# Top-p graph mixing kernel: adjacency propagation and attention sharing PSUM banks across the two pairs of a group

A Trainium2 kernel in raw Bass, reviewed for correctness before it was run.

## The reference

~~~python
import numpy as np
import jax
import jax.numpy as jnp
def _softmax(x, axis=-1):
    return jax.nn.softmax(x, axis=axis)
def _gelu(x):
    return jax.nn.gelu(x, approximate=True)
def _silu(x):
    return jax.nn.silu(x)
def _sigmoid(x):
    return jax.nn.sigmoid(x)
def _layernorm(x, axis=-1, eps=1e-05):
    m = jnp.mean(x, axis=axis, keepdims=True)
    v = jnp.var(x, axis=axis, keepdims=True)
    return (x - m) / jnp.sqrt(v + eps)
def _scatter_add(tgt, idx, src, axis=0):
    return tgt.at[idx].add(src)
def _segment_sum(src, seg, n):
    return jax.ops.segment_sum(src, seg, n)
kernel_name = 'mk_adj_preln_d1_adj_r2_6f37b6'
def setup_inputs(seed: int=0):
    np.random.seed(seed)
    _w = jnp.asarray
    def _rec_inputs():
        import jax
        import jax.numpy as jnp
        _gk = jax.random.key(seed)
        x = -0.0005207 + 1.001 * jax.random.normal(jax.random.fold_in(_gk, 1), (4096, 128), jnp.float32)
        _a = jax.random.bernoulli(jax.random.fold_in(_gk, 2), 0.000976562, (4096, 4096))
        _a = jnp.logical_or(_a, jnp.swapaxes(_a, -1, -2))
        _a = jnp.logical_or(_a, jnp.eye(4096, dtype=bool))
        _af = _a.astype(jnp.float32)
        _af = _af * jax.random.uniform(jax.random.fold_in(_gk, 3), (4096, 4096), jnp.float32, 0.05, 1)
        adj = _af
        return (x, adj)
    x, adj = _rec_inputs()
    def _L0_gnn_setup():
        import jax, jax.numpy as jnp
        import numpy as np
        D_IN = 128
        D_ATTN = 64
        STEPS = 2
        TOP_P = 0.9
        TAU = 1.0
        LN_EPS = 1e-05
        N_NODES = 4096
        def _top_p_attention(X, W1, W2, W3):
            q = X @ W1.T @ W2.T
            k = X @ W3.T
            logits = q @ k.T / TAU
            probs = jax.nn.softmax(logits, axis=-1)
            idx = jnp.argsort(-probs, axis=-1)
            sp = jnp.take_along_axis(probs, idx, axis=-1)
            cs = jnp.cumsum(sp, axis=-1)
            keep_sorted = cs - sp < TOP_P
            rows = jnp.arange(probs.shape[0])[:, None]
            mask = jnp.zeros(probs.shape, dtype=bool).at[rows, idx].set(keep_sorted)
            A = probs * mask
            return A / jnp.maximum(A.sum(-1, keepdims=True), 1e-12)
        key = jax.random.key(seed)
        ks = jax.random.split(key, 8)
        N, d, da, steps = (N_NODES, D_IN, D_ATTN, STEPS)
        X = jax.random.normal(ks[0], (N, d), dtype=jnp.float32)
        S = jax.random.uniform(ks[1], (N, N), dtype=jnp.float32)
        W1 = jax.random.normal(ks[2], (da, d), dtype=jnp.float32) / np.sqrt(d)
        W2 = jax.random.normal(ks[3], (da, da), dtype=jnp.float32) / np.sqrt(da)
        W3 = jax.random.normal(ks[4], (da, d), dtype=jnp.float32) / np.sqrt(d)
        U1 = jax.random.normal(ks[5], (steps, d, d), dtype=jnp.float32) / np.sqrt(d)
        U2 = jax.random.normal(ks[6], (steps, d, d), dtype=jnp.float32) / np.sqrt(d)
        ln_g = jnp.ones((d,), dtype=jnp.float32)
        ln_b = jnp.zeros((d,), dtype=jnp.float32)
        return {'X': X, 'S': S, 'W1': W1, 'W2': W2, 'W3': W3, 'U1': U1, 'U2': U2, 'ln_g': ln_g, 'ln_b': ln_b}
    _L0_gnn_all = _L0_gnn_setup()
    _L0_gnn_in = {k: v for k, v in _L0_gnn_all.items() if k in ('W1', 'W2', 'W3', 'U1', 'U2', 'ln_g', 'ln_b')}
    del _L0_gnn_all
    return {'x': x, 'adj': adj, 'L0_gnn_W1': _L0_gnn_in['W1'], 'L0_gnn_W2': _L0_gnn_in['W2'], 'L0_gnn_W3': _L0_gnn_in['W3'], 'L0_gnn_U1': _L0_gnn_in['U1'], 'L0_gnn_U2': _L0_gnn_in['U2'], 'L0_gnn_ln_g': _L0_gnn_in['ln_g'], 'L0_gnn_ln_b': _L0_gnn_in['ln_b']}
def reference(x, adj, L0_gnn_W1, L0_gnn_W2, L0_gnn_W3, L0_gnn_U1, L0_gnn_U2, L0_gnn_ln_g, L0_gnn_ln_b):
    import jax
    import jax.numpy as jnp
    def _L0_gnn_ref(X, S, W1, W2, W3, U1, U2, ln_g, ln_b):
        import jax, jax.numpy as jnp
        import numpy as np
        D_IN = 128
        D_ATTN = 64
        STEPS = 2
        TOP_P = 0.9
        TAU = 1.0
        LN_EPS = 1e-05
        N_NODES = 4096
        def _top_p_attention(X, W1, W2, W3):
            q = X @ W1.T @ W2.T
            k = X @ W3.T
            logits = q @ k.T / TAU
            probs = jax.nn.softmax(logits, axis=-1)
            idx = jnp.argsort(-probs, axis=-1)
            sp = jnp.take_along_axis(probs, idx, axis=-1)
            cs = jnp.cumsum(sp, axis=-1)
            keep_sorted = cs - sp < TOP_P
            rows = jnp.arange(probs.shape[0])[:, None]
            mask = jnp.zeros(probs.shape, dtype=bool).at[rows, idx].set(keep_sorted)
            A = probs * mask
            return A / jnp.maximum(A.sum(-1, keepdims=True), 1e-12)
        N = X.shape[0]
        R = S + jnp.eye(N, dtype=X.dtype)
        R = R / R.sum(-1, keepdims=True)
        Z = jnp.zeros_like(X)
        Xf = X
        Xa = X
        for n in range(STEPS):
            A = _top_p_attention(Xa, W1, W2, W3)
            Xf = R @ Xf
            Xa = A @ Xa
            Z = Z + Xf @ U1[n].T + Xa @ U2[n].T
        h = X + Z
        mu = h.mean(-1, keepdims=True)
        var = jnp.mean((h - mu) ** 2, axis=-1, keepdims=True)
        return (h - mu) / jnp.sqrt(var + LN_EPS) * ln_g + ln_b
    h = jnp.maximum(_layernorm(x, axis=-1), 0.0)
    x = x + _L0_gnn_ref(h, adj, L0_gnn_W1, L0_gnn_W2, L0_gnn_W3, L0_gnn_U1, L0_gnn_U2, L0_gnn_ln_g, L0_gnn_ln_b)
    return x
_drawn_inputs = setup_inputs
def setup_inputs(seed=0):
    import zlib
    import numpy as np
    out = dict(_drawn_inputs(seed))
    spreads = {'L0_gnn_ln_g': (1.0, 0.2), 'L0_gnn_ln_b': (0.0, 0.1)}
    factors = {}
    for name, (base, spread) in spreads.items():
        noise = np.random.default_rng([zlib.crc32(name.encode()), seed]).standard_normal(out[name].shape)
        drawn = base * np.exp(spread * noise) if base else spread * noise
        out[name] = jnp.asarray(drawn.astype(out[name].dtype))
    for name, factor in factors.items():
        out[name] = (out[name] * factor).astype(out[name].dtype)
    return out
~~~

## The kernel before

This version failed with a data race:

~~~text
PsumBankConflict: PSUM bank conflict (core 0): DVE READ(pv) and the earlier PE WRITE(pv) both use PSUM bank 7, partitions 0-31, and nothing orders them: the earlier instruction is PE instruction #4088 and engine DVE is only synchronized with PE instructions through #4048. Two engines may not access one 2048-byte PSUM bank within the same 32-partition quadrant at the same time, reads included and whether or not their bytes overlap (here partitions 0-127 on PE and 0-127 on DVE): the bank is one single-ported RAM per partition and the hardware does not arbitrate. On trn2 the NEFF runs to completion and NRT reports TRAINIUM_NC_ERROR_TYPE_PSUM_COLLISION (NRT_EXEC_COMPLETED_WITH_ERR, code 1004), a colliding read can return corrupted data and a colliding Activation or DVE write is mostly dropped; measured for every pairing of a PE write, an Activation read or write and a DVE read or write in one block, clean across quadrants and across banks. Order the two with a semaphore wait, or put them on different banks. (neuron-cc's scheduler fences such pairs, in a pass concourse does not run; Tile serializes the accesses to each PSUM bank.)
Prior Instruction I-8887 :  PE Matmult out=[dt.float32@pv_set+264:[[512, 128], [1, 128]]] in=[dt.float32@xf_set+2944:[[4096, 128], [1, 128]], dt.float32@s_ring1_set+1920:[[2048, 128], [1, 128]]] start_tensor_calc=False stop_tensor_calc=False tile_size=(128, 128) tile_position=(0, 0)  update:S[s_used1]++1
[cut]
~~~

~~~python
import concourse.bass as bass
from concourse import mybir
from contextlib import ExitStack
def top_p_graph_mix(nc, x, adj_t, w1_t, w2_tt, w3_tt, u_t, gain, shift, ident_d, out, xf_rows):
    f32, f16, bf16, i32 = mybir.dt.float32, mybir.dt.float16, mybir.dt.bfloat16, mybir.dt.int32
    ALU, ACT, AX = mybir.AluOpType, mybir.ActivationFunctionType, mybir.AxisListType
    P = 128
    N, D = x.shape
    T = N // P
    PAIRS = T // 2
    GROUPS = T // 4
    STEPS = 2
    DE = D + 2
    CH = 1024
    NCH = N // CH
    SJ = 4
    NSC = T // 2 // SJ
    SEG = 256
    NSEG = N // SEG
    ROUNDS = 6
    NTOP = 8 * ROUNDS
    KQ = 10.0
    SHIFT = 13.0
    QS = 256.0
    LS = 1.0 / (QS * QS)
    TAIL = 0.1
    Z10 = 1.2815516
    B10 = 1.7549833
    LN_EPS = 1e-5
    LNR = 2.0 ** -8
    EPS_COLLAPSE = 1.0 + 2.0 ** -22
    with ExitStack() as ctx:
        def sb(name, shape, dt=f32):
            return ctx.enter_context(nc.sbuf_tensor(name, shape, dt))
        def sem(name):
            return ctx.enter_context(nc.semaphore(name))
        e = [[sb(f"e{k}{v}", [P, N]) for v in range(2)] for k in range(2)]
        pm = [sb(f"pm{v}", [P, N]) for v in range(2)]
        hE = sb("hE", [P, T * DE])
        xaE = sb("xaE", [P, T * DE])
        xf = sb("xf", [P, T * D])
        q16 = sb("q16", [P, N], f16)
        k_hi = sb("k_hi", [P, N], f16)
        k_lo = sb("k_lo", [P, N], f16)
        junk = sb("junk", [P, N], bf16)
        s_ring = [sb(f"s_ring{i}", [P, SJ * 512]) for i in range(2)]
        pt = [sb(f"pt{i}", [P, 512]) for i in range(2)]
        out_t = sb("out_t", [P, 512])
        q1s = out_t[0:64, :]
        ident = sb("ident", [P, P])
        ones = sb("ones", [P, NTOP])
        w1 = sb("w1", [P, 64])
        w2 = sb("w2", [64, P])
        w3 = sb("w3", [P, P])
        zf = sb("zf", [P, 512])
        qhi = zf[:].bitcast(f16)[:, 0:512]
        rinv = sb("rinv", [P, T])
        rs = sb("rs", [P, 8])
        mu_row = sb("mu_row", [P, T])
        ks = sb("ks", [P, 1])
        ks16 = sb("ks16", [P, 1], f16)
        st32 = sb("st32", [P, 4 * T])
        mx = sb("mx", [P, 2 * NCH])
        cand = sb("cand", [P, 2 * NSEG * 8])
        top = sb("top", [P, 2 * NTOP])
        pre = sb("pre", [P, 2 * NTOP])
        wn = sb("wn", [P, 2 * NTOP])
        sm = sb("sm", [P, 64])
        flag = sb("flag", [P, 32])
        flag_t = sb("flag_t", [P, 32])
        flag_i = sb("flag_i", [P, 2], i32)
        cst = sb("cst", [P, 16])
        stat = [{n: sb(f"st_{n}{k}", [P, 2]) for n in
                 ("negm", "mu", "z", "f", "g0", "g1", "g2", "nt", "hi", "q", "d",
                  "t0", "t1", "t2", "pw", "npw", "l0", "l1", "lo", "w", "bh", "kq", "bb", "it", "a", "b", "c")} for k in range(2)]
        lg = [ctx.enter_context(nc.psum_tensor(f"lg{i}", [P, CH], f32)) for i in range(2)]
        aux = [ctx.enter_context(nc.psum_tensor(f"aux{i}", [P, 512], f32)) for i in range(2)]
        sacc = ctx.enter_context(nc.psum_tensor("sacc", [P, 512], f32))
        pv = ctx.enter_context(nc.psum_tensor("pv", [P, 512], f32))
        RS = 264
        ld_x, ld_w = sem("ld_x"), sem("ld_w")
        consts = sem("consts")
        ln_a, ln_b, ln_c, ln_d = sem("ln_centred"), sem("ln_squares"), sem("ln_var"), sem("ln_rstd")
        h_ready = sem("h_ready")
        su_xt, su_xts, su_q1, su_q1s = sem("su_xt"), sem("su_xts"), sem("su_q1"), sem("su_q1s")
        su_qk, su_split, su_ks, su_mu, su_done = (sem("su_qk"), sem("su_split"), sem("su_ks"),
                                                  sem("su_mu"), sem("su_done"))
        s_loaded = [sem(f"s_loaded{i}") for i in range(2)]
        s_used = [sem(f"s_used{i}") for i in range(2)]
        l_ready, l_evac, neg_ready = sem("l_ready"), sem("l_evac"), sem("neg_ready")
        act_step, pool_t = sem("act_step"), sem("pool_t")
        masked, aux_ready, pt_ready, pt_used = sem("masked"), sem("aux_ready"), sem("pt_ready"), sem("pt_used")
        pv_read = sem("pv_read")
        s_scaled = sem("s_scaled")
        zf_stored = sem("zf_stored")
        ld_f, fin_tr, fin_ts, fin_z, fin_h, fin_out, stored, fin_free = (sem("ld_f"), sem("fin_tr"), sem("fin_ts"),
                                                               sem("fin_z"), sem("fin_h"), sem("fin_out"), sem("stored"), sem("fin_free"))
        def row_tile(buf, t, w=D):
            return buf[:, bass.ds(t * DE, w)]
        srcE = [hE, xaE]
        src_f = [hE, xf]
        fw = [DE, D]
        fin_src = e[0][1]
        x_fin = e[0][0]
        h2 = e[1][0]
        sq = e[1][1]
        FT = [pm[0][:, 512 * a:512 * (a + 1)] for a in range(4)]
        gsb, bsb = pm[1][:, 0:D], pm[1][:, D:2 * D]
        us = [pm[1][:, D * (2 + a):D * (3 + a)] for a in range(4)]
        def prop(m, w=D):
            return sacc[:, DE * m:DE * m + w] if m < 3 else pv[:, RS:RS + w]
        def by_tile(buf, n=T, w=D):
            return buf.rearrange("p (t d) -> p t d", d=w)
        block = ctx.enter_context(nc.Block())
        @block.sync
        def _(sp):
            sp.dma_start(by_tile(e[0][0][:]), x.rearrange("(t p) d -> p t d", p=P)).then_inc(ld_x, 16)
            for dst, src in ((w1, w1_t), (w2, w2_tt), (w3, w3_tt), (ident, ident_d)):
                sp.dma_start(dst[:], src).then_inc(ld_w, 16)
            for s in range(STEPS):
                def store(g):
                    sp.wait_ge(s_scaled, GROUPS + g + 1)
                    sp.dma_start(xf_rows[bass.ds(g, 1)].rearrange("g p n -> (g p) n"), zf[:]).then_inc(zf_stored, 16)
                def blocks(g, first=False):
                    for c in range(2 * NSC):
                        i = c % 2
                        if c == 2 and s == 1 and not (isinstance(g, int) and g == 0):
                            store(g - 1)
                        if not (first and c < 2):
                            sp.wait_ge(s_used[i], (s * GROUPS + g) * NSC + c // 2)
                        sp.dma_start(s_ring[i][:], adj_t[bass.ds(g, 1), c].rearrange("g p n -> (g p) n")
                                     ).then_inc(s_loaded[i], 16)
                blocks(0, s == 0)
                with sp.Fori(1, GROUPS) as g:
                    blocks(g)
                if s == 1:
                    store(GROUPS - 1)
            sp.wait_ge(fin_h, 1)
            sp.wait_ge(zf_stored, 16 * GROUPS)
            sp.dma_start(by_tile(x_fin[:]), x.rearrange("(t p) d -> p t d", p=P)).then_inc(ld_f, 16)
            sp.dma_start(fin_src[:].rearrange("p (g n) -> p g n", n=4 * D), xf_rows.rearrange("g p n -> p g n")).then_inc(ld_f, 16)
            for a in range(4):
                sp.dma_start(us[a], u_t[a]).then_inc(ld_f, 16)
            sp.dma_start(gsb, gain).then_inc(ld_f, 16)
            sp.dma_start(bsb, shift).then_inc(ld_f, 16)
            sp.wait_ge(fin_out, 1)
            sp.dma_start(out.rearrange("(t p) d -> p t d", p=P), by_tile(h2[:])).then_inc(stored, 16)
            sp.wait_ge(stored, 16)
        @block.gpsimd
        def _(pool):
            def op(ins):
                pool.drain()
            g_ = nc.gpsimd
            tt, ts = g_.tensor_tensor, g_.tensor_scalar
            for c, val in enumerate((0.5, 2.718281828459045, -1.0, -0.5, 1.0 / N, LNR, -LNR, float(N))):
                g_.memset(cst[:, 2 * c:2 * c + 2], val)
            pool.drain()
            HALF, EULER, NEG1, NEGH, R_N, POSR, NEGR, NUM = (cst[:, 2 * c:2 * c + 2] for c in range(8))
            def rstd(n):
                pool.wait_ge(ln_c, n + 1)
                v = st32[:, 2 * T:3 * T]
                op(ts(v, v, 1.0 / D, LN_EPS, ALU.mult, ALU.add))
                tt(v, v, NEGH[:, 0:1].broadcast_to([P, T]), ALU.pow).then_inc(ln_d, 1)
            def pair(s, pr, k):
                gp = s * PAIRS + pr
                m = {n: t_[:] for n, t_ in stat[k].items()}
                z, d, t0, t1, t2, q, a, b, c = (m[n] for n in ("z", "d", "t0", "t1", "t2", "q", "a", "b", "c"))
                def clip(o, src, lo, hi):
                    for v in range(2):
                        c_ = slice(v, v + 1)
                        ts(o[:, c_], src[:, c_], lo[:, c_], hi if isinstance(hi, float) else hi[:, c_], ALU.max, ALU.min)
                    pool.drain()
                pool.wait_ge(act_step, 4 * gp + 1)
                op(tt(a, z, R_N, ALU.mult))
                op(tt(b, a, NEGR, ALU.pow))
                op(tt(a, a, POSR, ALU.pow))
                op(tt(a, a, b, ALU.subtract))
                op(ts(b, m["mu"], 2.0 * LNR, None, ALU.mult))
                op(tt(a, a, b, ALU.subtract))
                op(ts(a, a, 1.0 / LNR, 1e-6, ALU.mult, ALU.max))
                op(tt(b, a, HALF, ALU.pow))
                op(tt(a, a, m["mu"], ALU.add))
                op(ts(c, b, -Z10, None, ALU.mult))
                op(tt(a, a, c, ALU.add))
                op(tt(t0, EULER, a, ALU.pow))
                op(ts(m["lo"], z, 1.01 * TAIL / N, None, ALU.mult))
                clip(t0, t0, m["lo"], 0.98)
                ts(m["nt"], t0, -1.0, None, ALU.mult).then_inc(pool_t, 1)
                op(ts(d, z, TAIL, None, ALU.mult))
                op(tt(c, d, NEG1, ALU.pow))
                op(ts(m["pw"], b, 1.0 / B10, None, ALU.mult))
                op(ts(m["npw"], b, -1.0 / B10, None, ALU.mult))
                op(tt(q, t0, t0, ALU.mult))
                op(tt(q, q, m["pw"], ALU.mult))
                pool.wait_ge(act_step, 4 * gp + 2)
                op(tt(b, m["g0"], NUM, ALU.add))
                op(tt(b, b, t0, ALU.mult))
                op(ts(b, b, 0.5, None, ALU.mult))
                op(tt(b, b, m["f"], ALU.add))
                op(tt(m["l0"], z, b, ALU.subtract))
                op(tt(b, c, m["l0"], ALU.mult))
                op(ts(b, b, 1e-6, None, ALU.max))
                op(tt(c, b, m["npw"], ALU.pow))
                op(ts(c, c, 0.25, 4.0, ALU.max, ALU.min))
                op(tt(t1, t0, c, ALU.mult))
                clip(t1, t1, m["lo"], 0.98)
                ts(m["nt"], t1, -1.0, None, ALU.mult).then_inc(pool_t, 1)
                op(ts(a, m["l0"], 1e-9, None, ALU.max))
                op(tt(a, a, NEG1, ALU.pow))
                op(tt(a, a, q, ALU.mult))
                op(ts(q, a, KQ, 2.0, ALU.mult, ALU.min))
                def before_count(ta, tb):
                    op(tt(m["w"], ta, tb, ALU.add))
                    op(ts(m["w"], m["w"], 0.25, None, ALU.mult))
                    op(tt(b, tb, ta, ALU.subtract))
                    op(ts(m["bh"], b, 0.5, None, ALU.mult))
                    op(ts(m["kq"], q, KQ, None, ALU.mult))
                    op(tt(b, b, b, ALU.mult))
                    op(tt(c, q, q, ALU.mult))
                    op(tt(m["bb"], b, c, ALU.add))
                    op(tt(m["it"], tb, NEG1, ALU.pow))
                    op(ts(b, tb, 0.6, None, ALU.mult))
                    op(ts(c, tb, 1.6, None, ALU.mult))
                def secant(tb, tc, la, lb, ga, gb):
                    op(tt(a, ga, gb, ALU.subtract))
                    op(tt(q, a, m["w"], ALU.mult))
                    op(tt(lb, la, q, ALU.add))
                    op(tt(a, a, m["bh"], ALU.mult))
                    op(tt(a, a, m["kq"], ALU.add))
                    op(tt(a, a, NEG1, ALU.pow))
                    op(tt(q, a, m["bb"], ALU.mult))
                    op(tt(a, q, m["it"], ALU.mult))
                    op(tt(tc, d, lb, ALU.subtract))
                    op(tt(a, a, tc, ALU.mult))
                    op(tt(tc, tb, a, ALU.add))
                    clip(tc, tc, b, c)
                    clip(tc, tc, m["lo"], 0.98)
                before_count(t0, t1)
                pool.wait_ge(act_step, 4 * gp + 3)
                secant(t1, t2, m["l0"], m["l1"], m["g0"], m["g1"])
                ts(m["nt"], t2, -1.0, None, ALU.mult).then_inc(pool_t, 1)
                op(ts(q, q, KQ, None, ALU.mult))
                before_count(t1, t2)
                pool.wait_ge(act_step, 4 * gp + 4)
                secant(t2, t0, m["l1"], m["l0"], m["g1"], m["g2"])
                op(ts(a, q, SHIFT, None, ALU.mult))
                op(tt(a, a, t0, ALU.add))
                op(ts(b, m["g2"], 40.0 - N, 2.0, ALU.is_le, ALU.mult))
                ts(q, q, KQ, None, ALU.mult)
                for v in range(2):
                    last = ts(m["hi"][:, v:v + 1], a[:, v:v + 1], b[:, v:v + 1], None, ALU.max)
                last.then_inc(pool_t, 1)
            rstd(0)
            for s in range(STEPS):
                def group(g):
                    for u in range(2):
                        pair(s, 2 * g + u, u)
                with pool.Fori(0, GROUPS) as g:
                    group(g)
            rstd(1)
            rstd(2)
        @block.scalar
        def _(act):
            a_ = nc.scalar.activation
            def squares(n, dst, src):
                act.wait_ge(ln_a, n + 1)
                a_(dst, src, ACT.Square).then_inc(ln_b, 1)
            def setup(s):
                for c in range(N // 512):
                    i = 8 * s + c
                    act.wait_ge(su_xt, i + 1)
                    if c >= 2:
                        act.wait_ge(su_qk, i - 1)
                    a_(pt[c % 2][:], aux[c % 2][:], ACT.Copy).then_inc(su_xts, 1)
                    act.wait_ge(su_q1, i + 1)
                    a_(q1s, sacc[0:64, :], ACT.Copy).then_inc(su_q1s, 1)
            def exp(s, pr, k, v):
                gp = s * PAIRS + pr
                m = stat[k]
                if v == 0:
                    act.wait_ge(neg_ready, gp + 1)
                last = a_(e[k][v][:], e[k][v][:], ACT.Exp, bias=m["negm"][:, v:v + 1], scale=LS,
                          accum_out=m["z"][:, v:v + 1])
                if v == 1:
                    last.then_inc(act_step, 1)
            def probe(s, pr, k, n, name, v, first=False, last=False):
                act.drain()
                if first:
                    act.wait_ge(pool_t, 4 * (s * PAIRS + pr) + n + 1)
                m = stat[k]
                i = a_(junk[:], e[k][v][:], ACT.Relu if name == "f" else ACT.Sign,
                       bias=m["nt"][:, v:v + 1], accum_out=m[name][:, v:v + 1])
                if last:
                    i.then_inc(act_step, 1)
            def transposed(s, pr, lo, hi):
                gp = s * PAIRS + pr
                for i in range(lo, hi):
                    idx = 16 * gp + i
                    act.wait_ge(aux_ready, idx + 1)
                    if s > 0 or i >= 2 or not isinstance(pr, int) or pr > 0:
                        act.wait_ge(pt_used, idx - 1)
                    a_(pt[i % 2][:], aux[i % 2][:], ACT.Copy).then_inc(pt_ready, 1)
            EARLY = 4
            def phase(s, p, k, before, after):
                exp(s, p, k, 0)
                if before:
                    transposed(s, p - 2, EARLY, EARLY + 3)
                exp(s, p, k, 1)
                if before:
                    transposed(s, p - 2, EARLY + 3, 16)
                probe(s, p, k, 0, "f", 0, first=True)
                probe(s, p, k, 0, "f", 1)
                probe(s, p, k, 0, "g0", 0)
                probe(s, p, k, 0, "g0", 1, last=True)
                probe(s, p, k, 1, "g1", 0, first=True)
                probe(s, p, k, 1, "g1", 1, last=True)
                probe(s, p, k, 2, "g2", 0, first=True)
                if after:
                    transposed(s, p - 1, 0, EARLY // 2)
                probe(s, p, k, 2, "g2", 1, last=True)
                if after:
                    transposed(s, p - 1, EARLY // 2, EARLY)
            squares(0, pm[0][:], e[0][0][:])
            for s in range(STEPS):
                setup(s)
                phase(s, 0, 0, False, False)
                phase(s, 1, 1, False, True)
                with act.Fori(1, GROUPS) as g:
                    phase(s, 2 * g, 0, True, True)
                    phase(s, 2 * g + 1, 1, True, True)
                transposed(s, PAIRS - 2, EARLY, 16)
                transposed(s, PAIRS - 1, 0, 16)
            squares(1, sq[:], h2[:])
            for g in range(GROUPS):
                for a in range(4):
                    i = 4 * g + a
                    act.wait_ge(fin_tr, i + 1)
                    if g > 0 and a == 0:
                        act.wait_ge(fin_z, g)
                    a_(FT[a], aux[a % 2][:], ACT.Copy).then_inc(fin_ts, 1)
            squares(2, sq[:], h2[:])
        @block.vector
        def _(dve):
            v_ = nc.vector
            B = "p t d -> p t d"
            def op(ins):
                dve.drain()
            def ln_centre(n, buf, w_out=None):
                b3 = by_tile(buf)
                mean = st32[:, 0:T]
                op(v_.tensor_reduce(mean, b3, AX.X, ALU.add))
                op(v_.tensor_scalar(mean, mean, 1.0 / D, None, ALU.mult))
                v_.tensor_tensor(b3, b3, mean.unsqueeze(2).broadcast_to([P, T, D]), ALU.subtract).then_inc(ln_a, 1)
            def ln_var(n, sqb):
                dve.wait_ge(ln_b, n + 1)
                v_.tensor_reduce(st32[:, 2 * T:3 * T], by_tile(sqb), AX.X, ALU.add).then_inc(ln_c, 1)
                dve.wait_ge(ln_d, n + 1)
            rstd_b = st32[:, 2 * T:3 * T].unsqueeze(2).broadcast_to([P, T, D])
            def relu_rows(dst3, src):
                v_.scalar_tensor_tensor(dst3, by_tile(src), 0.0, rstd_b, ALU.max, ALU.mult).then_inc(h_ready, 1)
            def split(s):
                for c in range(N // 512):
                    i = 8 * s + c
                    cols = slice(512 * c, 512 * (c + 1))
                    dve.wait_ge(su_qk, i + 1)
                    qp, kp = lg[c % 2][:, 0:512], lg[c % 2][:, 512:1024]
                    v_.tensor_scalar(qhi, qp, QS, None, ALU.mult)
                    op(v_.tensor_scalar(k_hi[:, cols], kp, QS, None, ALU.mult))
                    v_.tensor_copy(q16[0:64, cols], qhi[0:64, :])
                    v_.scalar_tensor_tensor(q16[64:128, cols], qp[64:128, :], QS, qhi[64:128, :], ALU.mult, ALU.subtract)
                    v_.scalar_tensor_tensor(k_lo[:, cols], kp, QS, k_hi[:, cols], ALU.mult, ALU.subtract
                                            ).then_inc(su_split, 1)
                    dve.drain()
                op(v_.tensor_reduce(ks[:], k_hi[:], AX.X, ALU.add))
                v_.tensor_scalar(ks16[:], ks[:], 1.0 / N, None, ALU.mult).then_inc(su_ks, 1)
                dve.wait_ge(su_mu, s + 1)
                v_.tensor_scalar(mu_row[:], sacc[:, 0:T], LS, None, ALU.mult).then_inc(su_done, 1)
                dve.drain()
            def evacuate(s, pr, k):
                gp = s * PAIRS + pr
                for v in range(2):
                    for c in range(NCH):
                        i = v * NCH + c
                        dve.wait_ge(l_ready, 2 * NCH * gp + i + 1)
                        v_.tensor_scalar(e[k][v][:, CH * c:CH * (c + 1)], lg[i % 2][:], 1.0, None, ALU.mult, ALU.max,
                                         accum_out=mx[:, i:i + 1]).then_inc(l_evac, 1)
                dve.drain()
                m = stat[k]
                op(v_.tensor_reduce(sm[:, 60:62], mx[:].rearrange("p (v c) -> p v c", c=NCH), AX.X, ALU.max))
                op(v_.tensor_scalar(m["negm"][:], sm[:, 60:62], -LS, None, ALU.mult))
                v_.tensor_tensor(m["mu"][:], mu_row[:, bass.ds(2 * pr, 2)], m["negm"][:], ALU.add).then_inc(neg_ready, 1)
                dve.drain()
            LH, V8, TC, OK, DONE, TS, LOB, HIB, HI, A1, A2, A3, PAR = (sm[:, 2 * i:2 * i + 2] for i in range(13))
            def window_masks(k):
                for v in range(2):
                    v_.scalar_tensor_tensor(pm[v][:], e[k][v][:], HI[:, v:v + 1], e[k][v][:], ALU.is_lt, ALU.mult,
                                            accum_out=LH[:, v:v + 1])
                dve.drain()
            def window_search(k):
                d = stat[k]["d"]
                c3 = cand[:].rearrange("p (v s m) -> p v s m", v=2, m=8)
                for v in range(2):
                    for sg in range(NSEG):
                        v_.max(c3[:, v, sg, :], pm[v][:, SEG * sg:SEG * (sg + 1)])
                dve.drain()
                v_.tensor_reduce(V8, c3[:, :, :, 7], AX.X, ALU.max)
                for r in range(ROUNDS):
                    for v in range(2):
                        v_.max(top[:, NTOP * v + 8 * r:NTOP * v + 8 * (r + 1)], cand[:, NSEG * 8 * v:NSEG * 8 * (v + 1)])
                    dve.drain()
                    if r < ROUNDS - 1:
                        for v in range(2):
                            cv = cand[:, NSEG * 8 * v:NSEG * 8 * (v + 1)]
                            v_.match_replace(cv, top[:, NTOP * v + 8 * r:NTOP * v + 8 * (r + 1)], cv, -1.0)
                        dve.drain()
                for v in range(2):
                    c = slice(NTOP * v, NTOP * (v + 1))
                    v_.tensor_tensor_scan(pre[:, c], ones[:], top[:, c], LH[:, v:v + 1], ALU.mult, ALU.subtract)
                dve.drain()
                for v in range(2):
                    c = slice(NTOP * v, NTOP * (v + 1))
                    v_.scalar_tensor_tensor(wn[:, c], pre[:, c], d[:, v:v + 1], top[:, c], ALU.is_le, ALU.mult)
                v_.tensor_tensor(A1, LH, d[:], ALU.is_gt)
                dve.drain()
                op(v_.tensor_reduce(TC, wn[:].rearrange("p (v c) -> p v c", v=2), AX.X, ALU.max))
                op(v_.tensor_tensor(A2, TC, V8, ALU.is_gt))
                op(v_.tensor_tensor(OK, A1, A2, ALU.mult))
            def open_rows(reg):
                op(v_.tensor_tensor(A2, DONE[:, 0:1].broadcast_to([P, 2]), DONE, ALU.mult))
                op(v_.tensor_scalar(flag[:, 0:1], A2[:, 1:2], 0.5, None, ALU.is_lt))
                op(v_.transpose(flag_t[:], flag[:]))
                op(v_.tensor_reduce(flag_t[:, 0:1], flag_t[:, 0:32], AX.X, ALU.max))
                for q in range(1, 4):
                    v_.tensor_copy(flag_t[0:1, q:q + 1], flag_t[32 * q:32 * q + 1, 0:1])
                dve.drain()
                op(v_.tensor_reduce(flag_i[0:1, 0:1], flag_t[0:1, 0:4], AX.X, ALU.max))
                dve.load(reg, flag_i[0:1, 0:1])
            def retry(k, reg):
                m = stat[k]
                d, q = m["d"][:], m["q"][:]
                op(v_.tensor_tensor(A1, LH, d, ALU.is_gt))
                op(v_.tensor_scalar(A2, A1, -4.0, 4.0, ALU.mult, ALU.add))
                op(v_.tensor_tensor(A2, A2, HI, ALU.add))
                op(v_.tensor_tensor(HIB, HIB, A2, ALU.min))
                op(v_.tensor_scalar(A1, A1, -1.0, 1.0, ALU.mult, ALU.add))
                op(v_.tensor_tensor(A1, A1, HI, ALU.mult))
                op(v_.tensor_tensor(LOB, LOB, A1, ALU.max))
                op(v_.reciprocal(A1, HI))
                op(v_.tensor_tensor(A2, d, LH, ALU.subtract))
                op(v_.tensor_tensor(A1, A1, A2, ALU.mult))
                op(v_.tensor_scalar(A1, A1, 1.0 / KQ, SHIFT / KQ, ALU.mult, ALU.add))
                op(v_.tensor_tensor(A1, A1, q, ALU.mult))
                op(v_.tensor_tensor(A1, A1, HI, ALU.add))
                op(v_.tensor_tensor(A2, LOB, HIB, ALU.add))
                op(v_.tensor_scalar(A2, A2, 0.5, None, ALU.mult))
                op(v_.tensor_scalar(PAR, PAR, -1.0, 1.0, ALU.mult, ALU.add))
                op(v_.tensor_tensor(A3, A1, LOB, ALU.is_gt))
                op(v_.tensor_tensor(A3, A3, PAR, ALU.mult))
                op(v_.tensor_tensor(OK, A1, HIB, ALU.is_lt))
                op(v_.tensor_tensor(A3, A3, OK, ALU.mult))
                op(v_.tensor_tensor(A1, A1, A2, ALU.subtract))
                op(v_.tensor_tensor(A1, A1, A3, ALU.mult))
                op(v_.tensor_tensor(HI, A1, A2, ALU.add))
                window_masks(k)
                window_search(k)
                settle()
                op(v_.scalar_tensor_tensor(A1, LOB, EPS_COLLAPSE, HIB, ALU.mult, ALU.is_ge))
                op(v_.tensor_scalar(A2, DONE, -1.0, 1.0, ALU.mult, ALU.add))
                op(v_.tensor_tensor(A1, A1, A2, ALU.mult))
                op(v_.tensor_tensor(A2, A1, LOB, ALU.mult))
                op(v_.tensor_tensor(TS, TS, A2, ALU.add))
                op(v_.tensor_tensor(DONE, DONE, A1, ALU.add))
                open_rows(reg)
            def settle():
                op(v_.tensor_scalar(A1, DONE, -1.0, 1.0, ALU.mult, ALU.add))
                op(v_.tensor_tensor(A1, A1, OK, ALU.mult))
                op(v_.tensor_tensor(A2, A1, TC, ALU.mult))
                op(v_.tensor_tensor(TS, TS, A2, ALU.add))
                op(v_.tensor_tensor(DONE, DONE, A1, ALU.add))
            def attended(s, pr, u):
                gp = s * PAIRS + pr
                dve.wait_ge(pt_used, 16 * gp + 16)
                dst = xaE if s == 0 else hE
                for v in range(2):
                    v_.reciprocal(sm[:, 40 + v:41 + v], pv[:, DE * v + D:DE * v + D + 1])
                dve.drain()
                for v in range(2):
                    last = v_.tensor_scalar(row_tile(dst, 2 * pr + v), pv[:, DE * v:DE * v + D], sm[:, 40 + v:41 + v],
                                            None, ALU.mult)
                last.then_inc(pv_read, 1)
                dve.drain()
            def scaled(s, g):
                dve.wait_ge(s_used[1], (s * GROUPS + g + 1) * NSC)
                w = fw[s]
                prev = src_f[s][:, bass.ds(g * (4 * w), 4 * w)].rearrange("p (t d) -> p t d", d=w)[:, :, 0:D]
                dst = xf[:, bass.ds(g * (4 * D), 4 * D)] if s == 0 else zf[:]
                z3 = sacc[:, 0:3 * DE].rearrange("p (t d) -> p t d", d=DE)
                t3 = by_tile(zf[:], 4)
                if s == 0:
                    v_.tensor_scalar(rs[:, 0:3], z3[:, :, D], 1.0, None, ALU.add)
                    v_.tensor_scalar(rs[:, 3:4], pv[:, RS + D:RS + D + 1], 1.0, None, ALU.add)
                else:
                    if not isinstance(g, int) or g > 0:
                        dve.wait_ge(zf_stored, 16 * g)
                v_.tensor_tensor(t3[:, 0:3, :], z3[:, :, 0:D], prev[:, 0:3, :], ALU.add)
                v_.tensor_tensor(t3[:, 3, :], prop(3), prev[:, 3, :], ALU.add)
                dve.drain()
                if s == 0:
                    op(v_.reciprocal(rinv[:, bass.ds(g * 4, 4)], rs[:, 0:4]))
                v_.tensor_tensor(by_tile(dst, 4), t3, rinv[:, bass.ds(g * 4, 4)].unsqueeze(2).broadcast_to([P, 4, D]),
                                 ALU.mult).then_inc(s_scaled, 1)
                dve.drain()
            def finish(s, pr, k, reg, between):
                gp = s * PAIRS + pr
                m = stat[k]
                dve.wait_ge(pool_t, 4 * gp + 4)
                v_.tensor_copy(HI, m["hi"][:])
                v_.memset(DONE, 0.0)
                v_.memset(TS, 0.0)
                v_.memset(PAR, 0.0)
                v_.tensor_scalar(LOB, m["d"][:], 0.5 / N, None, ALU.mult)
                v_.memset(HIB, 2.5)
                dve.drain()
                if s > 0 or not isinstance(pr, int) or pr > 0:
                    dve.wait_ge(aux_ready, 16 * gp)
                window_masks(k)
                between()
                window_search(k)
                settle()
                open_rows(reg)
                with dve.While(lambda: dve.snap(reg) > 0):
                    retry(k, reg)
                for v in range(2):
                    v_.scalar_tensor_tensor(pm[v][:], e[k][v][:], TS[:, v:v + 1], e[k][v][:], ALU.is_ge, ALU.mult
                                            ).then_inc(masked, 1)
                dve.drain()
            reg = dve.alloc_register("open_rows")
            v_.memset(flag[:], 0.0)
            v_.memset(ones[:], 1.0)
            for buf in (hE, xaE):
                last = v_.memset(by_tile(buf[:], T, DE)[:, :, D:DE], 1.0)
            last.then_inc(consts, 1)
            dve.wait_ge(ld_x, 16)
            ln_centre(0, e[0][0][:])
            ln_var(0, pm[0][:])
            relu_rows(by_tile(hE[:], T, DE)[:, :, 0:D], e[0][0][:])
            dve.drain()
            for s in range(STEPS):
                split(s)
                evacuate(s, 0, 0)
                evacuate(s, 1, 1)
                def group(g, first=False, last=False):
                    for u in range(2):
                        pr = 2 * g + u
                        def between():
                            if not (first and u == 0):
                                attended(s, pr - 1, 1 - u)
                            if u == 0 and not first:
                                scaled(s, g - 1)
                        finish(s, pr, u, reg, between)
                        if not last:
                            evacuate(s, pr + 2, u)
                group(0, first=True)
                with dve.Fori(1, GROUPS - 1) as g:
                    group(g)
                group(GROUPS - 1, last=True)
                attended(s, PAIRS - 1, 1)
                scaled(s, GROUPS - 1)
            v_.memset(sm[:, 42:43], 0.0).then_inc(fin_h, 1)
            dve.wait_ge(ld_f, 16 * 8)
            v_.tensor_copy(h2[:], x_fin[:])
            dve.drain()
            ln_centre(1, h2[:])
            dve.wait_ge(ln_b, 2)
            v_.tensor_reduce(st32[:, 2 * T:3 * T], by_tile(sq[:]), AX.X, ALU.add).then_inc(ln_c, 1)
            dve.wait_ge(ln_d, 2)
            op(v_.scalar_tensor_tensor(by_tile(h2[:]), by_tile(h2[:]), 0.0, rstd_b, ALU.max, ALU.mult))
            for g in range(GROUPS):
                dve.wait_ge(fin_z, g + 1)
                c = slice(512 * g, 512 * (g + 1))
                v_.tensor_tensor(h2[:, c], h2[:, c], lg[g % 2][:, 0:512], ALU.add).then_inc(fin_free, 1)
            dve.drain()
            ln_centre(2, h2[:])
            dve.wait_ge(ln_b, 3)
            v_.tensor_reduce(st32[:, 2 * T:3 * T], by_tile(sq[:]), AX.X, ALU.add).then_inc(ln_c, 1)
            dve.wait_ge(ln_d, 3)
            op(v_.tensor_tensor(by_tile(h2[:]), by_tile(h2[:]), rstd_b, ALU.mult))
            op(v_.tensor_tensor(by_tile(h2[:]), by_tile(h2[:]), gsb.unsqueeze(1).broadcast_to([P, T, D]), ALU.mult))
            op(v_.tensor_tensor(by_tile(h2[:]), by_tile(h2[:]), bsb.unsqueeze(1).broadcast_to([P, T, D]), ALU.add))
            v_.tensor_tensor(h2[:], h2[:], x_fin[:], ALU.add).then_inc(fin_out, 1)
        @block.tensor
        def _(pe):
            mm, tr = nc.tensor.matmul, nc.tensor.transpose
            def setup(s):
                if s == 0:
                    pe.wait_ge(ld_w, 64)
                    pe.wait_ge(consts, 1)
                    pe.wait_ge(h_ready, 1)
                else:
                    pe.wait_ge(pv_read, PAIRS)
                    pe.wait_ge(s_scaled, GROUPS)
                for c in range(N // 512):
                    i = 8 * s + c
                    if c >= 2:
                        pe.wait_ge(su_xts, i - 1)
                    for m in range(4):
                        last = tr(aux[c % 2][:, P * m:P * (m + 1)], row_tile(srcE[s], 4 * c + m), ident[:])
                    last.then_inc(su_xt, 1)
                    pe.wait_ge(su_xts, i + 1)
                    if i > 0:
                        pe.wait_ge(su_q1s, i)
                    mm(sacc[0:64, :], w1[:], pt[c % 2][:], start=True, stop=True).then_inc(su_q1, 1)
                    pe.wait_ge(su_q1s, i + 1)
                    if c >= 2:
                        pe.wait_ge(su_split, i - 1)
                    mm(lg[c % 2][:, 0:512], w2[:], q1s, start=True, stop=True)
                    mm(lg[c % 2][:, 512:1024], w3[:], pt[c % 2][:], start=True, stop=True).then_inc(su_qk, 1)
                pe.wait_ge(su_ks, s + 1)
                for t in range(T):
                    last = mm(sacc[:, t:t + 1], q16[:, P * t:P * (t + 1)], ks16[:], start=True, stop=True)
                last.then_inc(su_mu, 1)
                pe.wait_ge(su_done, s + 1)
            def logits(s, pr, i):
                v, c = divmod(i, NCH)
                idx = 2 * NCH * (s * PAIRS + pr) + i
                if s > 0 or i >= 2 or not isinstance(pr, int) or pr > 0:
                    pe.wait_ge(l_evac, idx - 1)
                q = q16[:, bass.ds((2 * pr + v) * P, P)]
                for h in range(2):
                    o = lg[i % 2][:, 512 * h:512 * (h + 1)]
                    cols = slice(CH * c + 512 * h, CH * c + 512 * (h + 1))
                    mm(o, q, k_hi[:, cols], start=True, stop=False)
                    last = mm(o, q, k_lo[:, cols], start=False, stop=True)
                last.then_inc(l_ready, 1)
            def propagate(s, g, u):
                if u == 0 and (not isinstance(g, int) or g > 0):
                    pe.wait_ge(s_scaled, s * GROUPS + g)
                w = D + 1 if s == 0 else D
                for c in range(NSC):
                    cc = NSC * u + c
                    i = cc % 2
                    pe.wait_ge(s_loaded[i], 16 * ((s * GROUPS + g) * NSC + cc // 2 + 1))
                    for j in range(SJ):
                        n = cc * SJ + j
                        for m in range(4):
                            last = mm(prop(m, w), s_ring[i][:, 512 * j + P * m:512 * j + P * (m + 1)],
                                      src_f[s][:, n * fw[s]:n * fw[s] + w],
                                      start=n == 0, stop=n == T - 1, skip_group_check=True)
                    last.then_inc(s_used[i], 1)
            def attend(s, pr, v, q):
                idx = 16 * (s * PAIRS + pr) + 8 * v + q
                pe.wait_ge(pt_ready, idx + 1)
                for j in range(4):
                    t = 4 * q + j
                    last = mm(pv[:, DE * v:DE * v + D + 1], pt[q % 2][:, P * j:P * (j + 1)],
                              row_tile(srcE[s], t, D + 1), start=t == 0, stop=t == T - 1)
                last.then_inc(pt_used, 1)
            def iteration(s, g, u, last_group=False):
                pr = 2 * g + u
                gp = s * PAIRS + pr
                started = s > 0 or u > 0 or not isinstance(g, int) or g > 0
                if not last_group:
                    logits(s, pr + 2, 0)
                    logits(s, pr + 2, 1)
                if s == 0 and started:
                    pe.wait_ge(pv_read, gp)
                propagate(s, g, u)
                if s > 0:
                    pe.wait_ge(pv_read, gp)
                for n in range(16):
                    v, q = divmod(n, 8)
                    if q == 0:
                        pe.wait_ge(masked, 2 * gp + v + 1)
                    if started or n >= 2:
                        pe.wait_ge(pt_ready, 16 * gp + n - 1)
                    for m in range(4):
                        t = 4 * q + m
                        last = tr(aux[q % 2][:, P * m:P * (m + 1)], pm[v][:, P * t:P * (t + 1)], ident[:])
                    last.then_inc(aux_ready, 1)
                    if n in (1, 2, 3) and not last_group:
                        logits(s, pr + 2, 2 * n)
                        logits(s, pr + 2, 2 * n + 1)
                    if n > 0:
                        attend(s, pr, *divmod(n - 1, 8))
                attend(s, pr, 1, 7)
            for s in range(STEPS):
                setup(s)
                for pr in range(2):
                    for i in range(2 * NCH):
                        logits(s, pr, i)
                for u in range(2):
                    iteration(s, 0, u)
                with pe.Fori(1, GROUPS - 1) as g:
                    for u in range(2):
                        iteration(s, g, u)
                for u in range(2):
                    iteration(s, GROUPS - 1, u, last_group=True)
            pe.wait_ge(ld_f, 16 * 8)
            rows = ((xf, D), (xaE, DE), (fin_src, D), (hE, DE))
            for g in range(GROUPS):
                for a, (src, w) in enumerate(rows):
                    i = 4 * g + a
                    if i >= 2:
                        pe.wait_ge(fin_ts, i - 1)
                    for m in range(4):
                        t = 4 * g + m
                        last = tr(aux[a % 2][:, P * m:P * (m + 1)], src[:, w * t:w * t + D], ident[:])
                    last.then_inc(fin_tr, 1)
                pe.wait_ge(fin_ts, 4 * g + 4)
                if g >= 2:
                    pe.wait_ge(fin_free, g - 1)
                for m in range(4):
                    for a in range(4):
                        last = mm(lg[g % 2][:, P * m:P * (m + 1)], FT[a][:, P * m:P * (m + 1)], us[a],
                                  start=a == 0, stop=a == 3)
                last.then_inc(fin_z, 1)
    return nc
_IN = ["x", "adj_t", "w1_t", "w2_tt", "w3_tt", "u_t", "gain", "shift", "ident"]
def kernel(x, adj, L0_gnn_W1, L0_gnn_W2, L0_gnn_W3, L0_gnn_U1, L0_gnn_U2, L0_gnn_ln_g, L0_gnn_ln_b):
    import numpy as np
    import concourse.bacc as bacc
    from concourse import mybir
    from concourse.bass_utils import run_bass_kernel_spmd
    c = np.ascontiguousarray
    x, adj, w1, w2, w3, u1, u2 = (np.asarray(a) for a in (x, adj, L0_gnn_W1, L0_gnn_W2, L0_gnn_W3, L0_gnn_U1, L0_gnn_U2))
    n = x.shape[0]
    adj_t = c(adj.reshape(n // 512, 512, n // 512, 4, 128).transpose(0, 2, 4, 3, 1)).reshape(n // 512, n // 512, 128, 2048)
    arrays = {
        "x": c(x), "adj_t": adj_t, "w1_t": c(w1.T),
        "w2_tt": c(np.concatenate([w2.T, w2.T], 1)), "w3_tt": c(np.concatenate([w3.T, w3.T], 1)),
        "u_t": c(np.stack([u1[0].T, u2[0].T, u1[1].T, u2[1].T])),
        "gain": c(np.broadcast_to(np.asarray(L0_gnn_ln_g), (128, x.shape[1]))),
        "shift": c(np.broadcast_to(np.asarray(L0_gnn_ln_b), (128, x.shape[1]))),
        "ident": np.eye(128, dtype=np.float32),
    }
    nc = bacc.Bacc("TRN2", target_bir_lowering=False, num_devices=1)
    args = [nc.dram_tensor(f"in_{k}", arrays[k].shape, mybir.dt.from_np(arrays[k].dtype), kind="ExternalInput").ap()
            for k in _IN]
    out = nc.dram_tensor("out_0", x.shape, mybir.dt.float32, kind="ExternalOutput").ap()
    rows = nc.dram_tensor("xf_rows", (n // 512, 128, 512), mybir.dt.float32, kind="Internal").ap()
    top_p_graph_mix(nc, *args, out, rows)
    r = run_bass_kernel_spmd(nc, [{f"in_{k}": arrays[k] for k in _IN}], core_ids=[0])
    return r.results[0]["out_0"]
~~~

## The change

The kernel adds up four row tiles of the adjacency product per group while the top-p attention of two pairs runs beside it. Three tiles accumulate in `sacc`; the fourth shares the bank `pv` with the attention sums. This version treats the fourth tile as two half sums, one per pair: the first half is copied to SBUF (`half`) when the first pair's attention is read out, and is added back in `scaled`. Only one matmul per bank and accumulation opens the group with `start`, and the tensor engine waits for `pv_read` before propagating in both steps.

~~~diff
--- before.py
+++ after.py
@@ -44,10 +44,11 @@
         k_lo = sb("k_lo", [P, N], f16)
         junk = sb("junk", [P, N], bf16)
         s_ring = [sb(f"s_ring{i}", [P, SJ * 512]) for i in range(2)]
         pt = [sb(f"pt{i}", [P, 512]) for i in range(2)]
-        out_t = sb("out_t", [P, 512])
-        q1s = out_t[0:64, :]
+        q1s_b = sb("q1s", [P, 512])
+        q1s = q1s_b[0:64, :]
+        half = q1s_b[:, 0:D + 1]
         ident = sb("ident", [P, P])
         ones = sb("ones", [P, NTOP])
         w1 = sb("w1", [P, 64])
         w2 = sb("w2", [64, P])
@@ -482,8 +483,10 @@
                 dve.wait_ge(pt_used, 16 * gp + 16)
                 dst = xaE if s == 0 else hE
                 for v in range(2):
                     v_.reciprocal(sm[:, 40 + v:41 + v], pv[:, DE * v + D:DE * v + D + 1])
+                if u == 0:
+                    v_.tensor_copy(half[:, 0:D + 1 if s == 0 else D], pv[:, RS:RS + (D + 1 if s == 0 else D)])
                 dve.drain()
                 for v in range(2):
                     last = v_.tensor_scalar(row_tile(dst, 2 * pr + v), pv[:, DE * v:DE * v + D], sm[:, 40 + v:41 + v],
                                             None, ALU.mult)
@@ -497,14 +500,15 @@
                 z3 = sacc[:, 0:3 * DE].rearrange("p (t d) -> p t d", d=DE)
                 t3 = by_tile(zf[:], 4)
                 if s == 0:
                     v_.tensor_scalar(rs[:, 0:3], z3[:, :, D], 1.0, None, ALU.add)
-                    v_.tensor_scalar(rs[:, 3:4], pv[:, RS + D:RS + D + 1], 1.0, None, ALU.add)
+                    v_.scalar_tensor_tensor(rs[:, 3:4], pv[:, RS + D:RS + D + 1], 1.0, half[:, D:D + 1], ALU.add, ALU.add)
                 else:
                     if not isinstance(g, int) or g > 0:
                         dve.wait_ge(zf_stored, 16 * g)
                 v_.tensor_tensor(t3[:, 0:3, :], z3[:, :, 0:D], prev[:, 0:3, :], ALU.add)
-                v_.tensor_tensor(t3[:, 3, :], prop(3), prev[:, 3, :], ALU.add)
+                op(v_.tensor_tensor(t3[:, 3, :], prop(3), prev[:, 3, :], ALU.add))
+                v_.tensor_tensor(t3[:, 3, :], t3[:, 3, :], half[:, 0:D], ALU.add)
                 dve.drain()
                 if s == 0:
                     op(v_.reciprocal(rinv[:, bass.ds(g * 4, 4)], rs[:, 0:4]))
                 v_.tensor_tensor(by_tile(dst, 4), t3, rinv[:, bass.ds(g * 4, 4)].unsqueeze(2).broadcast_to([P, 4, D]),
@@ -644,9 +648,11 @@
                         n = cc * SJ + j
                         for m in range(4):
                             last = mm(prop(m, w), s_ring[i][:, 512 * j + P * m:512 * j + P * (m + 1)],
                                       src_f[s][:, n * fw[s]:n * fw[s] + w],
-                                      start=n == 0, stop=n == T - 1, skip_group_check=True)
+                                      start=n == 0 and m == 0 or c == j == 0 and m == 3,
+                                      stop=n == T - 1 or m == 3 and c == NSC - 1 and j == SJ - 1,
+                                      skip_group_check=True)
                     last.then_inc(s_used[i], 1)
             def attend(s, pr, v, q):
                 idx = 16 * (s * PAIRS + pr) + 8 * v + q
                 pe.wait_ge(pt_ready, idx + 1)
@@ -661,13 +667,11 @@
                 started = s > 0 or u > 0 or not isinstance(g, int) or g > 0
                 if not last_group:
                     logits(s, pr + 2, 0)
                     logits(s, pr + 2, 1)
-                if s == 0 and started:
+                if started:
                     pe.wait_ge(pv_read, gp)
                 propagate(s, g, u)
-                if s > 0:
-                    pe.wait_ge(pv_read, gp)
                 for n in range(16):
                     v, q = divmod(n, 8)
                     if q == 0:
                         pe.wait_ge(masked, 2 * gp + v + 1)
~~~

## The check

The check is the build for the chip, then a run in the instruction-level simulator with its race detector on. The run must end, and the outputs must be finite and agree with the reference within bounds. The ways it can end:

A. it passes
B. a data race: two accesses to the same memory (SBUF, PSUM or DRAM) that nothing orders, a PSUM bank conflict among them
C. a semaphore race: a wait that different increments can meet, or an increment or clear that is not ordered with a wait and can change what the wait sees
D. deadlock or hang: instructions wait on each other for ever, whether the build finds the cycle, the simulator stops, or the run times out
E. NaN or inf turns up in an output or on the way
F. wrong values: finite, but they differ from the reference by more than the check allows
G. a read of memory that was never written or still holds another tile's data, or an access out of bounds
H. the build refuses the kernel: no space, an operand or instruction that the hardware rules do not allow, or a check of the builder such as low-precision accumulation
I. the chip stops the program with an error

## The review, before the run

**`pv`, the bank of the reported conflict.** PE writes it in `propagate` (m == 3, columns 264 to 392) and in `attend` (0 to 128 and 130 to 258). DVE reads it in `attended` and `scaled`.
- `attended` first waits `pt_used >= 16*gp + 16`. That covers every attend of the pair and the propagation before it.
- PE then runs `if started: pe.wait_ge(pv_read, gp)` before `propagate` in both steps. `pv_read` rises once per pair, on the last `tensor_scalar`, after the drain that follows the new copy.
- The reported pair (step 1, n = 23, u = 1, against the read of the pair before) is therefore ordered.
- `scaled(s, g-1)` reads the second half later. PE's next `pv` write, at u = 0, also waits `s_scaled >= s*GROUPS + g`.
- At the step change, `setup(1)` waits `pv_read >= PAIRS` and `s_scaled >= GROUPS`.

**Written bits.** The Trainium skill (PSUM page) says a starting matmul clears the bits of its whole 2 KiB bank on the quadrants it writes.
- `sacc`: only n == 0, m == 0 starts. Tiles m = 1 and 2 find clear bits and overwrite; later n accumulate. Nothing else writes `sacc` between u = 0 and u = 1.
- `pv`: m == 3 starts at c == j == 0 of each half and finishes its 16 tiles before any attend starts. Attend v = 0 ends at t = 31 before v = 1 starts. Clearing leaves data in place, so columns 264 and up survive until read.
- Python precedence gives `(n==0 and m==0) or (c==j==0 and m==3)`, as needed. The matmuls carry `skip_group_check=True`.

**Is the right half saved?** `between` calls `attended(s, pr-1, 1-u)`. At u = 1 that is pair 2g with u = 0, so `half` gets n = 0..15. At u = 0 it is the second pair, with no copy, followed by `scaled`. The tail call passes u = 1. In step 0 the copy is 129 wide, and `rs[:, 3:4]` = pv + 1 + half[:, D]. In step 1 it is 128 wide and column D is not read.

**`half` aliases `q1s`.** ACT rewrites `q1s` in `setup(1)` only after `su_q1`, which follows PE's `s_scaled >= GROUPS`, so the last read of `half` is over. DVE's first copy in each step comes after its `su_qk` waits, hence after PE's reads of `q1s`. The allocation is the size of the old `out_t`.

**Same-engine hazards.** The prop(3) add is drained by `op` before the in-place add of `half`. The copy is drained before `pv_read`.

**Deadlock.** Step 1 now waits as step 0 did, and step 0 ran to its end in the earlier run.
- PE needs `attended(pr-1)`, inside `finish(pr)`. That needs ACT probes of pr and the first four transposes of pr-1, none of which needs propagation of pr.
- Step 1 adds the store. SP loads c = 0 and 1, waits `s_scaled`, stores, then continues. `scaled` waits `zf_stored >= 16*g`, met by the earlier store.
- `s_used[1]` rises by 2 per pair, so 4 = NSC per group, matching the wait.

**Finale, not reached before.**
- `ld_f` has 8 DMAs and waits for 128. `fin_h` orders `e` and `pm` reuse. `xf_rows` is read after `zf_stored >= 128`.
- `FT` reuse waits `fin_z`, `aux` reuse waits `fin_ts`, and `lg` reuse waits `fin_free`.
- `rows` order (Xf1, Xa1, Xf2, Xa2) matches `u_t`.

**Operands.** `scalar_tensor_tensor` and the adds of `prev` take one PSUM and one SBUF input. All new tiles are fp32 and in bounds.

**Numerics.** The hi/lo fp16 logits keep about 22 bits. The threshold is verified by `OK` and retried, so the estimate affects only speed.

**Least trust.** The values of step 1 and the finale, which the earlier run stopped before checking. The `start` pattern relies on the whole-bank clear for m = 1 and 2.

A 0.78, B 0.05, C 0.01, D 0.03, E 0.02, F 0.06, G 0.01, H 0.03, I 0.01

Forecast: A.

## The result

The version passed the check.

## Why

**The reported conflict.** The tool's instruction reads `xf_set+2944` and `s_ring1_set+1920`. Since 2944 / 128 = 23 and 1920 = 512·3 + 128·3, it is n = 23, m = 3. The source `xf` means step 1, and n ≥ 16 means u = 1.

In the version before, step 1 put `pe.wait_ge(pv_read, gp)` after `propagate`. PE could therefore write `pv` while `attended` of the pair before was still reading it. The DVE instruction is cut from the report, so naming `attended` rests on code order. An earlier `scaled` is excluded because PE waits for `s_scaled`, in `setup(1)` for group 0 and at u = 0 for the later groups; the `scaled` of the same group is excluded because DVE first waits for `s_used[1]`, which covers that write.

Now `if started: pe.wait_ge(pv_read, gp)` stands before `propagate` in both steps. The two runs bear this out: the old order raced in step 1, and the version with the new order passes.

**No hang from the wait.** At pr = 0 of step 1 the wait is already met, since `setup(1)` waited for the same count. For the wait of a later pair pr, the holder is `attended(pr-1)` inside `finish(pr)`, which waits `pt_used >= 16*gp + 16`, all 16 blocks of pr-1.
- ACT copies blocks 0 to 3 of pr-1 in `phase(pr)` and the rest in `phase(pr+1)`.
- The `exp` of `phase(pr+1)` needs `evacuate(pr+1)`, which DVE runs before `finish(pr)`. Its logits come from PE's iteration pr-1, the last at n = 3.
- To reach the logits at n = 3 PE needs only the copies of blocks 0 and 1, and `EARLY = 4` supplies them.
- In the last group ACT makes the remaining copies after its loop.

Nothing in this chain needs `propagate(pr)`. Step 0 already had this order and ran through: the failing PE instruction lies past `setup(1)`, which waits `pv_read >= PAIRS` and `s_scaled >= GROUPS`.

**Sums in `sacc`.** Three column ranges share one bank. By the Trainium skill's PSUM page, a starting matmul clears the written bits of its whole bank in the quadrants it writes. In `propagate` only m = 0 at n = 0 starts there now, so m = 1 and m = 2 find clear bits and overwrite. Had every m started at n = 0, the start of m = 2 would clear the bits of m = 0 and m = 1. Their n = 1 matmuls would then overwrite and lose the n = 0 term. The old flags did this, but that run stopped at the race, so the wrong values are not run.

**The fourth tile in `pv`.** Each attention sum's `start` clears the bits of columns 264 and up while leaving the data. A sum over both pairs would lose n = 0..15, so each half is finished alone.
- `attended(s, pr - 1, 1 - u)` copies the first half before its `pv_read` increment, with a drain between.
- PE overwrites those columns only after that increment.
- Passing `u` in place of `1 - u` would copy the second half and add it twice in every group but the last, which would get the half of the group before: finite, wrong values (not run).

**`half` on top of `q1s`.** The last read of `half` in step 0 is in `scaled(0, GROUPS - 1)`, which comes after the last `pv_read` increment. `pe.wait_ge(s_scaled, GROUPS)` in `setup(1)` keeps ACT from rewriting `q1s` before then. With `pv_read` alone the two would be unordered (not run).

**In-place add.** `op(...)` drains the `prop(3)` add before `half` is added to the same columns.

**Not settled.** No run leaves out the start flags, the copy or the wait singly. The pass shows that the set works, not that each piece is needed. The `start` at u = 1 in particular may be redundant, since the attention starts before it already leave those bits clear.

## On a chip

The sums in `sacc` lean on the whole-bank clearing of written bits, and those in `pv` on that clearing leaving the data in place; the Trainium skill's PSUM page reports both as measured on trn2. Nothing shown runs this kernel on a chip, so its timing there and the effect of the chip's own `Exp` and `pow` rounding on rows near the 0.9 cut stay open.

## The review in hindsight

The forecast was right. The deciding step was "PE then runs `if started: pe.wait_ge(pv_read, gp)` before `propagate` in both steps", joined to the reading of the tool text as step 1, n = 23, u = 1. The written-bit walk through `sacc` and `pv`, and the check of which u reaches the copy, closed the value risks of the changed lines by reading code.

One step was thinner than it looked. The deadlock paragraph says `attended(pr-1)` needs "ACT probes of pr and the first four transposes of pr-1". But `attended` waits `pt_used >= 16*gp + 16`, so all 16 are needed. Blocks 4 to 15 come from `phase(pr+1)`, or after ACT's loop at the end, and `phase(pr+1)` waits for `evacuate(pr+1)`. That chain also closes, because DVE evacuates pr+1 before `finish(pr)`. The conclusion stood, helped by the sound remark that step 0 had already run to its end with the same wait.

## What to carry to other kernels

When several accumulations share a PSUM bank, list every `start` in that bank in issue order and ask which unfinished sums lose their written bits; a sum that must span another's `start` on the same quadrants cannot go on accumulating there, and reading it out and adding it back is one way round. When one engine reads a shared bank, the wait for that reader belongs before another engine's first write of any kind to the bank on the same quadrants, not only before the write that replaces the same columns. After moving a wait earlier, follow the full count the holder needs, back to code that precedes the wait.
